# Splitting the adjacency hi/lo staging buffers into half-chunks with four-deep rotation and half-granular semaphores

A Trainium2 kernel in raw Bass, reviewed for correctness before it was run.

## The reference

~~~python
import numpy as np
import jax
import jax.numpy as jnp
def _softmax(x, axis=-1):
    return jax.nn.softmax(x, axis=axis)
def _gelu(x):
    return jax.nn.gelu(x, approximate=True)
def _silu(x):
    return jax.nn.silu(x)
def _sigmoid(x):
    return jax.nn.sigmoid(x)
def _layernorm(x, axis=-1, eps=1e-05):
    m = jnp.mean(x, axis=axis, keepdims=True)
    v = jnp.var(x, axis=axis, keepdims=True)
    return (x - m) / jnp.sqrt(v + eps)
def _scatter_add(tgt, idx, src, axis=0):
    return tgt.at[idx].add(src)
def _segment_sum(src, seg, n):
    return jax.ops.segment_sum(src, seg, n)
kernel_name = 'mk_adj_preln_d2_adj_r2_13609b'
def setup_inputs(seed: int=0):
    np.random.seed(seed)
    _w = jnp.asarray
    def _rec_inputs():
        import jax
        import jax.numpy as jnp
        _gk = jax.random.key(seed)
        x = -6.503e-05 + 0.07158 * jax.random.normal(jax.random.fold_in(_gk, 1), (8192, 128), jnp.float32)
        _w = (1.0 + jnp.arange(8192, dtype=jnp.float32)) ** (-0.5)
        _w = _w / _w.mean()
        _pij = jnp.clip(0.000244141 * _w[:, None] * _w[None, :], 0.0, 1.0)
        _a = jax.random.uniform(jax.random.fold_in(_gk, 2), (8192, 8192)) < _pij
        _a = jnp.logical_or(_a, jnp.eye(8192, dtype=bool))
        _af = _a.astype(jnp.float32)
        _af = _af / jnp.maximum(_af.sum(-1, keepdims=True), 1.0)
        adj = _af
        return (x, adj)
    x, adj = _rec_inputs()
    def _L0_gnn_setup():
        import jax, jax.numpy as jnp
        import numpy as np
        EPS = 1e-05
        MIN_NORM = 1e-15
        def _norm(x):
            return jnp.maximum(jnp.linalg.norm(x, axis=-1, keepdims=True), MIN_NORM)
        def _artanh(x):
            return jnp.arctanh(jnp.clip(x, -1.0 + EPS, 1.0 - EPS))
        def expmap0(u):
            un = _norm(u)
            return jnp.tanh(un) * u / un
        def logmap0(y):
            yn = _norm(y)
            return _artanh(yn) * y / yn
        def mobius_matvec(W, x):
            mx = x @ W
            xn = _norm(x)
            mxn = _norm(mx)
            res = jnp.tanh(mxn / xn * _artanh(xn)) * mx / mxn
            zero = jnp.all(mx == 0.0, axis=-1, keepdims=True)
            return jnp.where(zero, 0.0, res)
        def mobius_scalar_mul(r, x):
            xn = _norm(x)
            return jnp.tanh(r * _artanh(xn)) * x / xn
        def _clamp_abs(x, eps=1e-10):
            return jnp.where(x >= 0.0, jnp.maximum(x, eps), jnp.minimum(x, -eps))
        key = jax.random.key(seed)
        k1, k2, k3 = jax.random.split(key, 3)
        N, D_IN, D_OUT = (4096, 128, 128)
        AVG_DEG = 64.0
        v = 0.1 * jax.random.normal(k1, (N, D_IN), dtype=jnp.float32)
        X = expmap0(v)
        mask = (jax.random.uniform(k2, (N, N)) < AVG_DEG / N).astype(jnp.float32)
        mask = mask + jnp.eye(N, dtype=jnp.float32)
        A_hat = mask / mask.sum(-1, keepdims=True)
        W = jax.random.uniform(k3, (D_IN, D_OUT), dtype=jnp.float32)
        return {'X': X, 'A_hat': A_hat, 'W': W}
    _L0_gnn_all = _L0_gnn_setup()
    _L0_gnn_in = {k: v for k, v in _L0_gnn_all.items() if k in ('W',)}
    del _L0_gnn_all
    def _L1_gnn_setup():
        import jax, jax.numpy as jnp
        import numpy as np
        N = 4096
        D_IN = 128
        D_OUT = 128
        key = jax.random.key(seed)
        k1, k2, k3, k4 = jax.random.split(key, 4)
        x = jax.random.normal(k1, (N, D_IN), dtype=jnp.float32)
        adj = jax.random.uniform(k2, (N, N), dtype=jnp.float32)
        bound = 1.0 / np.sqrt(D_IN)
        W = jax.random.uniform(k3, (D_OUT, D_IN), minval=-bound, maxval=bound, dtype=jnp.float32)
        b = jax.random.uniform(k4, (D_OUT,), minval=-bound, maxval=bound, dtype=jnp.float32)
        return {'x': x, 'adj': adj, 'W': W, 'b': b}
    _L1_gnn_all = _L1_gnn_setup()
    _L1_gnn_in = {k: v for k, v in _L1_gnn_all.items() if k in ('W', 'b')}
    del _L1_gnn_all
    return {'x': x, 'adj': adj, 'L0_gnn_W': _L0_gnn_in['W'], 'L1_gnn_W': _L1_gnn_in['W'], 'L1_gnn_b': _L1_gnn_in['b']}
def reference(x, adj, L0_gnn_W, L1_gnn_W, L1_gnn_b):
    import jax
    import jax.numpy as jnp
    def _L0_gnn_ref(X, A_hat, W):
        import jax, jax.numpy as jnp
        import numpy as np
        EPS = 1e-05
        MIN_NORM = 1e-15
        def _norm(x):
            return jnp.maximum(jnp.linalg.norm(x, axis=-1, keepdims=True), MIN_NORM)
        def _artanh(x):
            return jnp.arctanh(jnp.clip(x, -1.0 + EPS, 1.0 - EPS))
        def expmap0(u):
            un = _norm(u)
            return jnp.tanh(un) * u / un
        def logmap0(y):
            yn = _norm(y)
            return _artanh(yn) * y / yn
        def mobius_matvec(W, x):
            mx = x @ W
            xn = _norm(x)
            mxn = _norm(mx)
            res = jnp.tanh(mxn / xn * _artanh(xn)) * mx / mxn
            zero = jnp.all(mx == 0.0, axis=-1, keepdims=True)
            return jnp.where(zero, 0.0, res)
        def mobius_scalar_mul(r, x):
            xn = _norm(x)
            return jnp.tanh(r * _artanh(xn)) * x / xn
        def _clamp_abs(x, eps=1e-10):
            return jnp.where(x >= 0.0, jnp.maximum(x, eps), jnp.minimum(x, -eps))
        XW = mobius_matvec(W, X)
        sq = jnp.sum(XW * XW, axis=-1, keepdims=True)
        gamma = 2.0 / jnp.maximum(1.0 - sq, EPS)
        nominator = A_hat @ (gamma * XW)
        denominator = _clamp_abs(A_hat @ (gamma - 1.0))
        two_mean = nominator / denominator
        m = mobius_scalar_mul(0.5, two_mean)
        r = A_hat.sum(-1, keepdims=True)
        AXW = mobius_scalar_mul(r, m)
        return expmap0(jax.nn.relu(logmap0(AXW)))
    def _L1_gnn_ref(x, adj, W, b):
        import jax, jax.numpy as jnp
        import numpy as np
        N = 4096
        D_IN = 128
        D_OUT = 128
        rowsum = adj.sum(axis=1)
        d_inv_sqrt = jnp.power(rowsum, -0.5)
        d_inv_sqrt = jnp.where(jnp.isinf(d_inv_sqrt), 0.0, d_inv_sqrt)
        adj_norm = d_inv_sqrt[:, None] * adj * d_inv_sqrt[None, :]
        h = adj_norm @ x
        return h @ W.T + b
    h = jnp.maximum(_layernorm(x, axis=-1), 0.0)
    x = x + _L0_gnn_ref(h, adj, L0_gnn_W)
    h = jnp.maximum(_layernorm(x, axis=-1), 0.0)
    x = x + _L1_gnn_ref(h, adj, L1_gnn_W, L1_gnn_b)
    return x
_drawn_inputs = setup_inputs
def setup_inputs(seed=0):
    import zlib
    import numpy as np
    out = dict(_drawn_inputs(seed))
    spreads = {}
    factors = {}
    for name, (base, spread) in spreads.items():
        noise = np.random.default_rng([zlib.crc32(name.encode()), seed]).standard_normal(out[name].shape)
        drawn = base * np.exp(spread * noise) if base else spread * noise
        out[name] = jnp.asarray(drawn.astype(out[name].dtype))
    for name, factor in factors.items():
        out[name] = (out[name] * factor).astype(out[name].dtype)
    return out
~~~

## The kernel before

This version passed the check below.

~~~python
from contextlib import ExitStack
import numpy as np
import concourse.bass as bass
from concourse import mybir
F32 = mybir.dt.float32
F32R = mybir.dt.float32r
U32 = mybir.dt.uint32
ALU = mybir.AluOpType
ACT = mybir.ActivationFunctionType
P = 128
D = 128
NT = 64
N = P * NT
Q = 4
G = NT // Q
CJ = NT // Q
CHUNK = Q * Q * P
CHUNKS = G * CJ
PAIRS = G // 2
PC = 2 * CJ
PT = 2 * Q
RAW = 4
VW = D + 2
PB = 16
NB = NT // PB
LN_EPS = 1e-5
MIN_NORM = 1e-15
ONE = float(np.float32(1.0 - 1e-5))
CLIP = float(np.arctanh(np.float64(np.float32(ONE))))
def build_program(nc, x, adj, W0, W1T, b1, ident_in, out):
    with ExitStack() as ctx:
        def sb(name, shape, dt=F32):
            return ctx.enter_context(nc.sbuf_tensor(name, shape, dt))
        def sem(name):
            return ctx.enter_context(nc.semaphore(name))
        x_sb = sb("x_sb", [P, NT, D])
        z_sb = sb("z_sb", [P, NT, D])
        v_cat = sb("v_cat", [P, NT, 2 * VW], F32R)
        v_l1 = v_cat[:].rearrange("p t c -> p (t c)")[:, 0:NT * 2 * D].rearrange("p (t c) -> p t c", t=NT)
        raw = sb("raw", [P, RAW, CHUNK])
        hi = sb("hi", [P, 2, CHUNK], F32R)
        lo = sb("lo", [P, 2, CHUNK], F32R)
        featT = sb("featT", [P, 2, Q * P])
        num_lo = sb("num_lo", [P, Q, VW])
        dr = sb("dr", [P, NT, 2])
        w0_sb = sb("w0_sb", [P, D])
        w1t_sb = sb("w1t_sb", [P, D])
        b_sb = sb("b_sb", [P, D])
        ident = sb("ident", [P, P])
        squares = sb("squares", [P, PT, D], mybir.dt.bfloat16)
        held = sb("held", [P, 1])
        dinv = sb("dinv", [P, NT])
        bn6 = sb("bn6", [P, PB, 6])
        mv = sb("mv", [P, 2, PB, 2])
        rstd = sb("rstd", [P, 2, PB])
        sq2 = sb("sq2", [P, 2, 2, PB])
        cols = sb("cols", [P, 24, 2 * PB])
        num = ctx.enter_context(nc.psum_tensor("num", [P, 8, 512], F32))
        x_landed = [sem(f"x_landed{b}") for b in range(NB)]
        consts_landed = sem("consts_landed")
        slot_landed = [sem(f"slot_landed{s}") for s in range(RAW)]
        hi_ready = sem("hi_ready")
        lo_ready = sem("lo_ready")
        chunk_used = sem("chunk_used")
        banks_free = sem("banks_free")
        dve_chain = sem("dve_chain")
        act_chain = sem("act_chain")
        ones_set = sem("ones_set")
        var_ready = sem("var_ready")
        std_ready = sem("std_ready")
        h_ready = sem("h_ready")
        hT_ps = sem("hT_ps")
        hT_ready = sem("hT_ready")
        mx_ready = sem("mx_ready")
        sums_ready = sem("sums_ready")
        norms_ready = sem("norms_ready")
        ln_in = sem("ln_in")
        ln_out = sem("ln_out")
        th_in = sem("th_in")
        th_out = sem("th_out")
        v_ready = sem("v_ready")
        vhi_ready = sem("vhi_ready")
        vlo_ready = sem("vlo_ready")
        numlo_ready = sem("numlo_ready")
        n_norm = sem("n_norm")
        e_ln_in = sem("e_ln_in")
        e_ln_out = sem("e_ln_out")
        u_scale = sem("u_scale")
        u_norm = sem("u_norm")
        e_th_in = sem("e_th_in")
        e_th_out = sem("e_th_out")
        x1_var = sem("x1_var")
        x1_std = sem("x1_std")
        v1_scale = sem("v1_scale")
        v1_ready = sem("v1_ready")
        x1b_ready = sem("x1b_ready")
        v2hi_ready = sem("v2hi_ready")
        v2lo_ready = sem("v2lo_ready")
        agg_ready = sem("agg_ready")
        lin_ready = sem("lin_ready")
        out_ready = sem("out_ready")
        stored = sem("stored")
        x_dram = x.rearrange("(p t) d -> p t d", t=NT)
        out_dram = out.rearrange("(p t) d -> p t d", t=NT)
        block = ctx.enter_context(nc.Block())
        @block.sync
        def _(sp):
            sp.dma_start(x_sb[:, 0:PB, :], x_dram[:, 0:PB, :]).then_inc(x_landed[0], 16)
            for dst, src in ((ident, ident_in), (w0_sb, W0), (w1t_sb, W1T)):
                sp.dma_start(dst[:], src).then_inc(consts_landed, 16)
            sp.dma_start(b_sb[:], b1.rearrange("(o d) -> o d", o=1).to_broadcast([P, D])).then_inc(consts_landed, 16)
            for b in range(1, NB):
                sp.dma_start(x_sb[:, b * PB:(b + 1) * PB, :], x_dram[:, b * PB:(b + 1) * PB, :]).then_inc(x_landed[b], 16)
            def load(c, slot):
                sp.dma_start(raw[:, slot, :], adj[bass.ds(c * P, P), :]).then_inc(slot_landed[slot], 16)
            def store(g):
                sp.wait_ge(out_ready, g + 1)
                sp.dma_start(out_dram[:, bass.ds(g * Q, Q), :], x_sb[:, bass.ds(g * Q, Q), :]).then_inc(stored, 16)
            for s in range(RAW):
                load(s, s)
            with sp.Fori(1, CHUNKS // RAW) as u:
                for s in range(RAW):
                    sp.wait_ge(lo_ready, u * RAW + (s - RAW + 1))
                    load(u * RAW + s, s)
            def pair(p):
                first = isinstance(p, int)
                for k in range(PC):
                    sp.wait_ge(lo_ready, p * PC + (CHUNKS + k - RAW + 1))
                    load(p * PC + k, k % RAW)
                    if k == 10 and not first:
                        store(p * 2 + (-1))
                    if k == 26:
                        store(p * 2)
            pair(0)
            with sp.Fori(1, PAIRS) as p:
                pair(p)
            store(G - 1)
            sp.wait_ge(stored, 16 * G)
        @block.gpsimd
        def _(pool):
            nc.gpsimd.memset(v_cat[:, :, D + 1:D + 2].bitcast(F32), 1.0).then_inc(ones_set, 1)
            nc.gpsimd.memset(v_cat[:, :, VW + D + 1:VW + D + 2].bitcast(F32), 0.0).then_inc(ones_set, 1)
            pool.wait_ge(consts_landed, 64)
            def residual(p):
                pool.wait_ge(v1_ready, p + 1)
                xs = x_sb[:, bass.ds(p * PT, PT), :]
                bias = b_sb[:].rearrange("p (o d) -> p o d", o=1).to_broadcast([P, PT, D])
                nc.gpsimd.tensor_tensor(xs, xs, bias, ALU.add).then_inc(x1b_ready, 1)
            with pool.Fori(0, PAIRS) as p:
                residual(p)
        @block.scalar
        def _(act):
            def std(b):
                act.wait_ge(var_ready, b + 1)
                nc.scalar.activation(rstd[:, b % 2, :], rstd[:, b % 2, :], ACT.Sqrt).then_inc(std_ready, 1)
            def h_norms(b):
                act.wait_ge(h_ready, b + 1)
                for i in range(PB):
                    ins = nc.scalar.activation(lo[:, 0, i * D:(i + 1) * D], z_sb[:, b * PB + i, :], ACT.Square,
                                               accum_out=sq2[:, b % 2, 0, i:i + 1])
                ins.then_inc(act_chain, 1)
            def move_hT(b):
                for q in range(b * Q, b * Q + Q):
                    act.wait_ge(hT_ps, q + 1)
                    if q >= 2:
                        act.wait_ge(mx_ready, q - 1)
                    nc.scalar.activation(featT[:, q % 2, :], num[:, 6 + q % 2, :], ACT.Copy).then_inc(hT_ready, 1)
            def mx_norms(b):
                act.wait_ge(mx_ready, b * Q + Q)
                act.wait_ge(act_chain, 2 * b + 1)
                for i in range(PB):
                    q = b * Q + i // Q
                    ins = nc.scalar.activation(lo[:, 1, i * D:(i + 1) * D], num[:, q % 6, (i % Q) * D:(i % Q + 1) * D], ACT.Square,
                                               accum_out=sq2[:, b % 2, 1, i:i + 1])
                ins.then_inc(act_chain, 1)
                act.wait_ge(act_chain, 2 * b + 2)
                nc.scalar.activation(cols[:, 0, :], sq2[:, b % 2, :, :].rearrange("p a b -> p (a b)"), ACT.Sqrt).then_inc(norms_ready, 1)
            for b in range(NB):
                std(b)
                h_norms(b)
                move_hT(b)
                mx_norms(b)
                act.wait_ge(ln_in, b + 1)
                nc.scalar.activation(cols[:, 5, 0:PB], cols[:, 4, 0:PB], ACT.Ln).then_inc(ln_out, 1)
                act.wait_ge(th_in, b + 1)
                nc.scalar.activation(cols[:, 12, 0:PB], cols[:, 11, 0:PB], ACT.Tanh).then_inc(th_out, 1)
                act.wait_ge(v_ready, b + 1)
                act.wait_ge(ones_set, 2)
                nc.scalar.activation(v_cat[:, b * PB:(b + 1) * PB, 0:D], z_sb[:, b * PB:(b + 1) * PB, :], ACT.Copy)
                nc.scalar.activation(v_cat[:, b * PB:(b + 1) * PB, D], cols[:, 15, 0:PB], ACT.Copy).then_inc(vhi_ready, 1)
            chain0 = 2 * NB
            def split_hi(p, k, done):
                c0 = done + k
                act.wait_ge(slot_landed[k % RAW], p * (PC // RAW * 16) + (16 * (c0 // RAW) + 16))
                if not (isinstance(p, int) and c0 < 2):
                    act.wait_ge(chunk_used, p * PC + (c0 - 1))
                nc.scalar.activation(hi[:, k % 2, :], raw[:, k % RAW, :], ACT.Copy).then_inc(hi_ready, 1)
            def take_num_lo(g, par):
                act.wait_ge(chunk_used, g * CJ + CJ)
                act.wait_ge(banks_free, g + 2)
                nc.scalar.activation(num_lo[:], num[:, 4 * par:4 * par + 4, VW:2 * VW], ACT.Copy).then_inc(numlo_ready, 1)
            def tile_norms(t0, base):
                for i in range(PT):
                    ins = nc.scalar.activation(squares[:, i, :], z_sb[:, bass.ds(t0 + i, 1), :].rearrange("p a b -> p (a b)"), ACT.Square,
                                               accum_out=sq2[:, 0, base, i:i + 1])
                return ins
            def wait_holder():
                nc.scalar.activation(held[:], cols[:, 13, 0:1], ACT.Copy)
            def epilogue_step(k, p):
                t0 = p * PT + (-PT)
                if k == 2:
                    take_num_lo(p * 2 + (-1), 1)
                if k == 3:
                    act.wait_ge(banks_free, p * 2 + 2)
                    tile_norms(t0, 0).then_inc(act_chain, 1)
                    act.wait_ge(act_chain, p * 2 + (chain0 - 1))
                    nc.scalar.activation(cols[:, 0, 0:PT], sq2[:, 0, 0, 0:PT], ACT.Sqrt).then_inc(n_norm, 1)
                if k == 5:
                    act.wait_ge(e_ln_in, p)
                    nc.scalar.activation(cols[:, 5, 0:PT], cols[:, 4, 0:PT], ACT.Ln).then_inc(e_ln_out, 1)
                if k == 7:
                    act.wait_ge(u_scale, p)
                    wait_holder()
                    for i in range(PT):
                        zt = z_sb[:, bass.ds(t0 + i, 1), :].rearrange("p a b -> p (a b)")
                        ins = nc.scalar.activation(zt, zt, ACT.Relu, scale=cols[:, 13, i:i + 1])
                    ins.then_inc(act_chain, 1)
                if k == 8:
                    act.wait_ge(act_chain, p * 2 + chain0)
                    wait_holder()
                    tile_norms(t0, 1).then_inc(u_norm, 1)
                    act.wait_ge(u_norm, p * 2 + (-1))
                    nc.scalar.activation(cols[:, 0, 0:PT], sq2[:, 0, 1, 0:PT], ACT.Sqrt).then_inc(u_norm, 1)
                if k == 9:
                    act.wait_ge(e_th_in, p)
                    nc.scalar.activation(cols[:, 12, 0:PT], cols[:, 11, 0:PT], ACT.Tanh).then_inc(e_th_out, 1)
                if k == 11:
                    act.wait_ge(x1_var, p)
                    nc.scalar.activation(cols[:, 16, 0:2 * PT], cols[:, 16, 0:2 * PT], ACT.Sqrt).then_inc(x1_std, 1)
                if k == 12:
                    act.wait_ge(v1_scale, p)
                    wait_holder()
                    for i in range(PT):
                        zt = z_sb[:, bass.ds(t0 + i, 1), :].rearrange("p a b -> p (a b)")
                        xt = x_sb[:, bass.ds(t0 + i, 1), :].rearrange("p a b -> p (a b)")
                        ins = nc.scalar.activation(zt, xt, ACT.Relu, scale=cols[:, 18, i:i + 1], bias=cols[:, 19, i:i + 1])
                    ins.then_inc(v1_ready, 1)
            def pair0(p):
                first = isinstance(p, int)
                for k in range(PC):
                    split_hi(p, k, 0)
                    if not first:
                        epilogue_step(k, p)
                    if k == CJ + 2:
                        take_num_lo(p * 2, 0)
            pair0(0)
            with act.Fori(1, PAIRS) as p:
                pair0(p)
            def split_v_hi(b):
                act.wait_ge(chunk_used, CHUNKS)
                act.wait_ge(v1_ready, 2 * b + 2)
                nc.scalar.activation(v_l1[:, b * PB:(b + 1) * PB, 0:D], z_sb[:, b * PB:(b + 1) * PB, :], ACT.Copy).then_inc(v2hi_ready, 1)
            def take_agg(g, par):
                act.wait_ge(chunk_used, g * CJ + (CHUNKS + CJ))
                if not (isinstance(g, int) and g < 1):
                    act.wait_ge(lin_ready, g)
                nc.scalar.activation(featT[:, par, :], num[:, par, :], ACT.Copy).then_inc(agg_ready, 1)
            def pair1(p):
                first = isinstance(p, int)
                for k in range(PC):
                    split_hi(p, k, CHUNKS)
                    if first:
                        epilogue_step(k, PAIRS)
                        if k < CJ and k % Q == 1:
                            split_v_hi(k // Q)
                    elif k == 2:
                        take_agg(p * 2 + (-1), 1)
                    if k == CJ + 2:
                        take_agg(p * 2, 0)
            pair1(0)
            with act.Fori(1, PAIRS) as p:
                pair1(p)
            take_agg(G - 1, 1)
        @block.vector
        def _(dve):
            count = [0]
            def link(ins, base=0):
                count[0] += 1
                ins.then_inc(dve_chain, 1)
                dve.wait_ge(dve_chain, base + count[0])
            V = nc.vector
            def artanh_before_ln(z, n, base):
                link(V.tensor_scalar(cols[:, 2, 0:n], z, -1.0, 1.0, ALU.mult, ALU.add), base)
                link(V.reciprocal(cols[:, 3, 0:n], cols[:, 2, 0:n]), base)
                return V.scalar_tensor_tensor(out=cols[:, 4, 0:n], in0=z, scalar=1.0, in1=cols[:, 3, 0:n],
                                              op0=ALU.add, op1=ALU.mult)
            def artanh_series(z, n, base):
                w, s = cols[:, 6, 0:n], cols[:, 7, 0:n]
                V.tensor_scalar(cols[:, 8, 0:n], z, 0.1, None, ALU.is_lt)
                link(V.tensor_tensor(w, z, z, ALU.mult), base)
                link(V.tensor_scalar(s, w, 1.0 / 9, None, ALU.mult), base)
                for c in (1.0 / 7, 1.0 / 5, 1.0 / 3):
                    link(V.scalar_tensor_tensor(out=s, in0=s, scalar=c, in1=w, op0=ALU.add, op1=ALU.mult), base)
                link(V.scalar_tensor_tensor(out=s, in0=s, scalar=1.0, in1=z, op0=ALU.add, op1=ALU.mult), base)
            def artanh_after_ln(n, base, between=lambda: None):
                a = cols[:, 9, 0:n]
                link(V.tensor_scalar(a, cols[:, 5, 0:n], 0.5, None, ALU.mult), base)
                between()
                link(V.copy_predicated(a, cols[:, 8, 0:n].bitcast(U32), cols[:, 7, 0:n]), base)
                return a
            def stats(b):
                dve.wait_ge(x_landed[b], 16)
                for i in range(PB):
                    ins = V.bn_stats(bn6[:, i, :], x_sb[:, b * PB + i, :])
                link(ins)
                for i in range(PB):
                    ins = V.bn_aggr(mv[:, b % 2, i, :], bn6[:, i, :])
                link(ins)
                V.tensor_scalar(rstd[:, b % 2, :], mv[:, b % 2, :, 1], LN_EPS, None, ALU.add).then_inc(var_ready, 1)
            def h_of(b):
                dve.wait_ge(std_ready, b + 1)
                link(V.reciprocal(rstd[:, b % 2, :], rstd[:, b % 2, :]))
                for i in range(PB):
                    ins = V.tensor_scalar(z_sb[:, b * PB + i, :], x_sb[:, b * PB + i, :], mv[:, b % 2, i, 0:1],
                                          rstd[:, b % 2, i:i + 1], ALU.subtract, ALU.mult)
                link(ins)
                zb = z_sb[:, b * PB:(b + 1) * PB, :]
                V.tensor_scalar(zb, zb, 0.0, None, ALU.max).then_inc(h_ready, 1)
            def operand(b):
                n = PB
                dve.wait_ge(norms_ready, b + 1)
                norms = cols[:, 1, :]
                link(V.tensor_scalar(norms, cols[:, 0, :], MIN_NORM, None, ALU.max))
                z = cols[:, 10, 0:n]
                link(V.tensor_scalar(z, norms[:, 0:n], ONE, None, ALU.min))
                artanh_before_ln(z, n, 0).then_inc(ln_in, 1)
                artanh_series(z, n, 0)
                rn = cols[:, 14, :]
                link(V.reciprocal(rn, norms))
                w = cols[:, 11, 0:n]
                link(V.tensor_tensor(w, norms[:, n:2 * n], rn[:, 0:n], ALU.mult))
                dve.wait_ge(ln_out, b + 1)
                a = artanh_after_ln(n, 0)
                V.tensor_tensor(w, w, a, ALU.mult).then_inc(th_in, 1)
                dve.wait_ge(th_out, b + 1)
                c, s, gm = cols[:, 13, 0:n], cols[:, 16, 0:n], cols[:, 17, 0:n]
                link(V.tensor_tensor(c, cols[:, 12, 0:n], rn[:, n:2 * n], ALU.mult))
                link(V.tensor_tensor(s, c, cols[:, 0, n:2 * n], ALU.mult))
                link(V.tensor_tensor(s, s, s, ALU.mult))
                link(V.tensor_scalar(s, s, -1.0, 1.0, ALU.mult, ALU.add))
                link(V.tensor_scalar(s, s, LN_EPS, None, ALU.max))
                link(V.reciprocal(gm, s))
                link(V.scalar_tensor_tensor(out=c, in0=gm, scalar=2.0, in1=c, op0=ALU.mult, op1=ALU.mult))
                V.tensor_scalar(cols[:, 15, 0:n], gm, 2.0, -1.0, ALU.mult, ALU.add)
                for i in range(Q):
                    q = b * Q + i
                    zq = z_sb[:, q * Q:(q + 1) * Q, :]
                    mx = num[:, q % 6, :].rearrange("p (a b) -> p a b", a=Q)
                    cb = cols[:, 13, i * Q:(i + 1) * Q].rearrange("p (a o) -> p a o", o=1).to_broadcast([P, Q, D])
                    ins = V.tensor_tensor(zq, mx, cb, ALU.mult)
                ins.then_inc(v_ready, 1)
                dve.wait_ge(vhi_ready, b + 1)
                vb = v_cat[:, b * PB:(b + 1) * PB, :]
                V.tensor_tensor(vb[:, :, VW:VW + D], z_sb[:, b * PB:(b + 1) * PB, :], vb[:, :, 0:D].bitcast(F32), ALU.subtract)
                V.tensor_tensor(vb[:, :, VW + D], cols[:, 15, 0:n], vb[:, :, D].bitcast(F32), ALU.subtract).then_inc(vlo_ready, 1)
            stats(0)
            h_of(0)
            for b in range(NB):
                if b + 1 < NB:
                    stats(b + 1)
                operand(b)
                if b + 1 < NB:
                    h_of(b + 1)
            dve.wait_ge(vlo_ready, NB)
            V.memset(cols[:, 20, 0:1], 0.0).then_inc(banks_free, 2)
            chain0 = count[0]
            def split_lo(p, k, done):
                dve.wait_ge(hi_ready, p * PC + (done + k + 1))
                V.tensor_tensor(lo[:, k % 2, :], raw[:, k % RAW, :], hi[:, k % 2, :].bitcast(F32), ALU.subtract).then_inc(lo_ready, 1)
            def take_num(g, par):
                dve.wait_ge(numlo_ready, g + 1)
                bank = num[:, 4 * par:4 * par + 4, :]
                V.tensor_tensor(z_sb[:, bass.ds(g * Q, Q), :], bank[:, :, 0:D], num_lo[:, :, 0:D], ALU.add)
                V.tensor_tensor(dr[:, bass.ds(g * Q, Q), :], bank[:, :, D:VW], num_lo[:, :, D:VW], ALU.add).then_inc(banks_free, 1)
            LINKS = 31
            def epilogue_step(k, p):
                n = PT
                base = p * LINKS + (chain0 - LINKS)
                t0 = p * PT + (-PT)
                den = dr[:, bass.ds(t0, n), 0:1].rearrange("p a b -> p (a b)")
                r = dr[:, bass.ds(t0, n), 1:2].rearrange("p a b -> p (a b)")
                z, tn, inv, w = cols[:, 10, 0:n], cols[:, 1, 0:n], cols[:, 14, 0:n], cols[:, 11, 0:n]
                if k == 2:
                    count[0] = 0
                    take_num(p * 2 + (-1), 1)
                if k == 3:
                    dve.wait_ge(banks_free, p * 2 + 2)
                    ge, lt = cols[:, 15, 0:n], cols[:, 16, 0:n]
                    V.tensor_scalar(ge, den, 0.0, None, ALU.is_ge)
                    link(V.tensor_scalar(lt, den, 0.0, None, ALU.is_lt), base)
                    V.scalar_tensor_tensor(out=ge, in0=den, scalar=1e-10, in1=ge, op0=ALU.max, op1=ALU.mult)
                    link(V.scalar_tensor_tensor(out=lt, in0=den, scalar=-1e-10, in1=lt, op0=ALU.min, op1=ALU.mult), base)
                    link(V.tensor_tensor(inv, ge, lt, ALU.add), base)
                    link(V.reciprocal(inv, inv), base)
                if k == 4:
                    dve.wait_ge(n_norm, p)
                    link(V.scalar_tensor_tensor(out=tn, in0=inv, scalar=-1.0, in1=inv, op0=ALU.mult, op1=ALU.max), base)
                    link(V.tensor_tensor(tn, tn, cols[:, 0, 0:n], ALU.mult), base)
                    link(V.tensor_scalar(tn, tn, MIN_NORM, None, ALU.max), base)
                    link(V.tensor_scalar(z, tn, ONE, None, ALU.min), base)
                    artanh_before_ln(z, n, base).then_inc(e_ln_in, 1)
                if k == 5:
                    artanh_series(z, n, base)
                    link(V.reciprocal(tn, tn), base)
                    link(V.tensor_tensor(inv, inv, tn, ALU.mult), base)
                if k == 6:
                    dve.wait_ge(e_ln_out, p)
                    a = artanh_after_ln(n, base, lambda: V.tensor_scalar(w, r, 0.5, None, ALU.mult))
                    link(V.tensor_tensor(w, w, a, ALU.mult), base)
                    link(V.tensor_scalar(w, w, CLIP, -CLIP, ALU.min, ALU.max), base)
                    V.tensor_tensor(cols[:, 13, 0:n], w, inv, ALU.mult).then_inc(u_scale, 1)
                if k == 8:
                    dve.wait_ge(u_norm, p * 2)
                    V.tensor_scalar(w, cols[:, 0, 0:n], MIN_NORM, None, ALU.max).then_inc(e_th_in, 1)
                if k == 9:
                    dve.wait_ge(e_th_in, p)
                    link(V.reciprocal(cols[:, 15, 0:n], w), base)
                    dve.wait_ge(e_th_out, p)
                    link(V.tensor_tensor(cols[:, 15, 0:n], cols[:, 15, 0:n], cols[:, 12, 0:n], ALU.mult), base)
                    for i in range(n):
                        xt = x_sb[:, bass.ds(t0 + i, 1), :].rearrange("p a b -> p (a b)")
                        zt = z_sb[:, bass.ds(t0 + i, 1), :].rearrange("p a b -> p (a b)")
                        ins = V.scalar_tensor_tensor(out=xt, in0=zt, scalar=cols[:, 15, i:i + 1], in1=xt, op0=ALU.mult, op1=ALU.add)
                    link(ins, base)
                if k == 10:
                    for i in range(n):
                        ins = V.bn_stats(bn6[:, i, :], x_sb[:, bass.ds(t0 + i, 1), :].rearrange("p a b -> p (a b)"))
                    link(ins, base)
                    zero = cols[:, 15, 0:n]
                    V.tensor_scalar(zero, r, 0.0, None, ALU.is_equal)
                    for i in range(n):
                        ins = V.bn_aggr(mv[:, 0, i, :], bn6[:, i, :])
                    link(ins, base)
                    V.tensor_scalar(cols[:, 16, 0:n], mv[:, 0, 0:n, 1], LN_EPS, None, ALU.add)
                    link(V.tensor_tensor(cols[:, 16, n:2 * n], r, zero, ALU.add), base)
                    V.tensor_scalar(cols[:, 17, 0:n], zero, -1.0, 1.0, ALU.mult, ALU.add).then_inc(x1_var, 1)
                if k == 11:
                    dve.wait_ge(x1_std, p)
                    link(V.reciprocal(cols[:, 16, 0:2 * n], cols[:, 16, 0:2 * n]), base)
                    dt = dinv[:, bass.ds(t0, n)]
                    link(V.tensor_tensor(dt, cols[:, 16, n:2 * n], cols[:, 17, 0:n], ALU.mult), base)
                    link(V.tensor_tensor(cols[:, 18, 0:n], cols[:, 16, 0:n], dt, ALU.mult), base)
                    V.scalar_tensor_tensor(out=cols[:, 19, 0:n], in0=mv[:, 0, 0:n, 0], scalar=-1.0, in1=cols[:, 18, 0:n],
                                           op0=ALU.mult, op1=ALU.mult).then_inc(v1_scale, 1)
                    assert count[0] == LINKS
            def pair0(p):
                first = isinstance(p, int)
                for k in range(PC):
                    split_lo(p, k, 0)
                    if not first:
                        epilogue_step(k, p)
                    if k == CJ + 2:
                        take_num(p * 2, 0)
            pair0(0)
            with dve.Fori(1, PAIRS) as p:
                pair0(p)
            def split_v_lo(b):
                dve.wait_ge(v2hi_ready, b + 1)
                vb = v_l1[:, b * PB:(b + 1) * PB, :]
                V.tensor_tensor(vb[:, :, D:2 * D], z_sb[:, b * PB:(b + 1) * PB, :], vb[:, :, 0:D].bitcast(F32), ALU.subtract).then_inc(v2lo_ready, 1)
            def output(g, par):
                dve.wait_ge(lin_ready, g + 1)
                for q in range(Q):
                    xt = x_sb[:, bass.ds(g * Q + q, 1), :].rearrange("p a b -> p (a b)")
                    ins = V.scalar_tensor_tensor(out=xt, in0=num[:, 2 + par, q * D:(q + 1) * D], scalar=dinv[:, bass.ds(g * Q + q, 1)],
                                                 in1=xt, op0=ALU.mult, op1=ALU.add)
                ins.then_inc(out_ready, 1)
            def pair1(p):
                first = isinstance(p, int)
                for k in range(PC):
                    split_lo(p, k, CHUNKS)
                    if first:
                        epilogue_step(k, PAIRS)
                        if k < CJ and k % Q == 1:
                            split_v_lo(k // Q)
                        if k == CJ:
                            dve.wait_ge(x1b_ready, PAIRS)
                    elif k == 4:
                        output(p * 2 + (-1), 1)
                    if k == CJ + 4:
                        output(p * 2, 0)
            pair1(0)
            with dve.Fori(1, PAIRS) as p:
                pair1(p)
            output(G - 1, 1)
        @block.tensor
        def _(pe):
            pe.wait_ge(consts_landed, 64)
            for q in range(G):
                b = q // Q
                pe.wait_ge(h_ready, b + 1)
                if q >= 2:
                    pe.wait_ge(hT_ready, q - 1)
                for i in range(Q):
                    ins = nc.tensor.transpose(num[:, 6 + q % 2, i * P:(i + 1) * P], z_sb[:, q * Q + i, :], ident[:])
                ins.then_inc(hT_ps, 1)
                pe.wait_ge(hT_ready, q + 1)
                if q >= 6:
                    pe.wait_ge(v_ready, (q - 6) // Q + 1)
                for i in range(Q):
                    ins = nc.tensor.matmul(num[:, q % 6, i * D:(i + 1) * D], featT[:, q % 2, i * P:(i + 1) * P], w0_sb[:], start=True, stop=True)
                ins.then_inc(mx_ready, 1)
            pe.wait_ge(vlo_ready, NB)
            def chunk0(par, s, quad, value, first, last):
                pe.wait_ge(lo_ready, value)
                for jq in range(Q):
                    v = v_cat[:, bass.ds(quad * Q + jq, 1), :].rearrange("p a b -> p (a b)")
                    for q in range(Q):
                        at = slice((jq * Q + q) * P, (jq * Q + q + 1) * P)
                        nc.tensor.matmul(num[:, 4 * par + q, 0:2 * VW], hi[:, s, at], v, start=first and jq == 0, stop=False, skip_group_check=True)
                        ins = nc.tensor.matmul(num[:, 4 * par + q, 0:VW], lo[:, s, at], v[:, 0:VW], start=False, stop=last and jq == Q - 1, skip_group_check=True)
                ins.then_inc(chunk_used, 1)
            with pe.Fori(0, PAIRS) as p:
                for par in range(2):
                    pe.wait_ge(banks_free, p * 2 + (par + 1))
                    for s in range(2):
                        chunk0(par, s, s, p * PC + (par * CJ + s + 1), s == 0, False)
                    with pe.Fori(1, CJ // 2) as u:
                        for s in range(2):
                            chunk0(par, s, u * 2 + s, p * PC + u * 2 + (par * CJ + s + 1), False, False)
            def linear(g, par):
                pe.wait_ge(agg_ready, g + 1)
                if not (isinstance(g, int) and g < 1):
                    pe.wait_ge(out_ready, g)
                for q in range(Q):
                    ins = nc.tensor.matmul(num[:, 2 + par, q * D:(q + 1) * D], featT[:, par, q * P:(q + 1) * P], w1t_sb[:], start=True, stop=True)
                ins.then_inc(lin_ready, 1)
            def pair1(p):
                first = isinstance(p, int)
                for par in range(2):
                    if first:
                        pe.wait_ge(banks_free, G + 1)
                    else:
                        pe.wait_ge(agg_ready, p * 2 + (par - 1))
                    for k in range(CJ):
                        pe.wait_ge(lo_ready, p * PC + (CHUNKS + par * CJ + k + 1))
                        if first and par == 0 and k % Q == 0:
                            pe.wait_ge(v2lo_ready, k // Q + 1)
                        acc = num[:, par, :]
                        for jq in range(Q):
                            v = v_l1[:, k * Q + jq, :]
                            at = slice(jq * Q * P, (jq + 1) * Q * P)
                            nc.tensor.matmul(acc, v[:, 0:D], hi[:, k % 2, at], start=k == 0 and jq == 0, stop=False, skip_group_check=True)
                            nc.tensor.matmul(acc, v[:, 0:D], lo[:, k % 2, at], start=False, stop=False, skip_group_check=True)
                            ins = nc.tensor.matmul(acc, v[:, D:2 * D], hi[:, k % 2, at], start=False, stop=k == CJ - 1 and jq == Q - 1, skip_group_check=True)
                        ins.then_inc(chunk_used, 1)
                        if k == 3 and not (first and par == 0):
                            linear(p * 2 + (par - 1), 1 - par)
            pair1(0)
            with pe.Fori(1, PAIRS) as p:
                pair1(p)
            linear(G - 1, 1)
def kernel(x, adj, L0_gnn_W, L1_gnn_W, L1_gnn_b):
    import concourse.bacc as _bacc
    from concourse.bass_utils import run_bass_kernel_spmd as _run
    a = np.asarray(adj).reshape(P, G, Q, P, CJ, Q).transpose(1, 4, 3, 5, 2, 0)
    arrays = {
        "x": np.ascontiguousarray(x),
        "adj": np.ascontiguousarray(a).reshape(CHUNKS * P, CHUNK),
        "W0": np.ascontiguousarray(L0_gnn_W),
        "W1T": np.ascontiguousarray(np.asarray(L1_gnn_W).T),
        "b1": np.ascontiguousarray(L1_gnn_b),
        "identity": np.eye(P, dtype=np.float32),
    }
    nc = _bacc.Bacc("TRN2", target_bir_lowering=False, num_devices=1)
    args = [nc.dram_tensor(n, v.shape, mybir.dt.from_np(v.dtype), kind="ExternalInput").ap() for n, v in arrays.items()]
    args.append(nc.dram_tensor("out", (N, D), F32, kind="ExternalOutput").ap())
    build_program(nc, *args)
    r = _run(nc, [arrays], core_ids=[0])
    return r.results[0]["out"]
~~~

## The change

The kernel splits each adjacency chunk into a rounded F32R part and a remainder before the tensor engine consumes them. This version cuts every 2048-column chunk into two 1024-column halves and rotates `hi` and `lo` through four half-size buffers instead of two full ones, in the same SBUF space. `hi_ready`, `lo_ready` and the renamed `half_used` now count halves. ScalarE, VectorE and TensorE can therefore hand work over at a finer grain, and matmuls start as soon as the first half of a chunk is ready.

~~~diff
--- before.py
+++ after.py
@@ -19,8 +19,10 @@
 PAIRS = G // 2
 PC = 2 * CJ
 PT = 2 * Q
 RAW = 4
+HALF = CHUNK // 2
+BUF = 4
 VW = D + 2
 PB = 16
 NB = NT // PB
 LN_EPS = 1e-5
@@ -37,10 +39,10 @@
         z_sb = sb("z_sb", [P, NT, D])
         v_cat = sb("v_cat", [P, NT, 2 * VW], F32R)
         v_l1 = v_cat[:].rearrange("p t c -> p (t c)")[:, 0:NT * 2 * D].rearrange("p (t c) -> p t c", t=NT)
         raw = sb("raw", [P, RAW, CHUNK])
-        hi = sb("hi", [P, 2, CHUNK], F32R)
-        lo = sb("lo", [P, 2, CHUNK], F32R)
+        hi = sb("hi", [P, BUF, HALF], F32R)
+        lo = sb("lo", [P, BUF, HALF], F32R)
         featT = sb("featT", [P, 2, Q * P])
         num_lo = sb("num_lo", [P, Q, VW])
         dr = sb("dr", [P, NT, 2])
         w0_sb = sb("w0_sb", [P, D])
@@ -60,9 +62,9 @@
         consts_landed = sem("consts_landed")
         slot_landed = [sem(f"slot_landed{s}") for s in range(RAW)]
         hi_ready = sem("hi_ready")
         lo_ready = sem("lo_ready")
-        chunk_used = sem("chunk_used")
+        half_used = sem("half_used")
         banks_free = sem("banks_free")
         dve_chain = sem("dve_chain")
         act_chain = sem("act_chain")
         ones_set = sem("ones_set")
@@ -119,14 +121,14 @@
             for s in range(RAW):
                 load(s, s)
             with sp.Fori(1, CHUNKS // RAW) as u:
                 for s in range(RAW):
-                    sp.wait_ge(lo_ready, u * RAW + (s - RAW + 1))
+                    sp.wait_ge(lo_ready, u * (2 * RAW) + 2 * (s - RAW + 1))
                     load(u * RAW + s, s)
             def pair(p):
                 first = isinstance(p, int)
                 for k in range(PC):
-                    sp.wait_ge(lo_ready, p * PC + (CHUNKS + k - RAW + 1))
+                    sp.wait_ge(lo_ready, p * (2 * PC) + 2 * (CHUNKS + k - RAW + 1))
                     load(p * PC + k, k % RAW)
                     if k == 10 and not first:
                         store(p * 2 + (-1))
                     if k == 26:
@@ -149,15 +151,16 @@
             with pool.Fori(0, PAIRS) as p:
                 residual(p)
         @block.scalar
         def _(act):
+            spare = lo[:].rearrange("p b n -> p (b n)").rearrange("p (s i d) -> p s i d", s=2, i=PB)
             def std(b):
                 act.wait_ge(var_ready, b + 1)
                 nc.scalar.activation(rstd[:, b % 2, :], rstd[:, b % 2, :], ACT.Sqrt).then_inc(std_ready, 1)
             def h_norms(b):
                 act.wait_ge(h_ready, b + 1)
                 for i in range(PB):
-                    ins = nc.scalar.activation(lo[:, 0, i * D:(i + 1) * D], z_sb[:, b * PB + i, :], ACT.Square,
+                    ins = nc.scalar.activation(spare[:, 0, i, :], z_sb[:, b * PB + i, :], ACT.Square,
                                                accum_out=sq2[:, b % 2, 0, i:i + 1])
                 ins.then_inc(act_chain, 1)
             def move_hT(b):
                 for q in range(b * Q, b * Q + Q):
@@ -169,9 +172,9 @@
                 act.wait_ge(mx_ready, b * Q + Q)
                 act.wait_ge(act_chain, 2 * b + 1)
                 for i in range(PB):
                     q = b * Q + i // Q
-                    ins = nc.scalar.activation(lo[:, 1, i * D:(i + 1) * D], num[:, q % 6, (i % Q) * D:(i % Q + 1) * D], ACT.Square,
+                    ins = nc.scalar.activation(spare[:, 1, i, :], num[:, q % 6, (i % Q) * D:(i % Q + 1) * D], ACT.Square,
                                                accum_out=sq2[:, b % 2, 1, i:i + 1])
                 ins.then_inc(act_chain, 1)
                 act.wait_ge(act_chain, 2 * b + 2)
                 nc.scalar.activation(cols[:, 0, :], sq2[:, b % 2, :, :].rearrange("p a b -> p (a b)"), ACT.Sqrt).then_inc(norms_ready, 1)
@@ -191,13 +194,15 @@
             chain0 = 2 * NB
             def split_hi(p, k, done):
                 c0 = done + k
                 act.wait_ge(slot_landed[k % RAW], p * (PC // RAW * 16) + (16 * (c0 // RAW) + 16))
-                if not (isinstance(p, int) and c0 < 2):
-                    act.wait_ge(chunk_used, p * PC + (c0 - 1))
-                nc.scalar.activation(hi[:, k % 2, :], raw[:, k % RAW, :], ACT.Copy).then_inc(hi_ready, 1)
+                for h in range(2):
+                    n0 = 2 * c0 + h
+                    if not (isinstance(p, int) and n0 < BUF):
+                        act.wait_ge(half_used, p * (2 * PC) + (n0 - BUF + 1))
+                    nc.scalar.activation(hi[:, n0 % BUF, :], raw[:, k % RAW, h * HALF:(h + 1) * HALF], ACT.Copy).then_inc(hi_ready, 1)
             def take_num_lo(g, par):
-                act.wait_ge(chunk_used, g * CJ + CJ)
+                act.wait_ge(half_used, g * (2 * CJ) + 2 * CJ)
                 act.wait_ge(banks_free, g + 2)
                 nc.scalar.activation(num_lo[:], num[:, 4 * par:4 * par + 4, VW:2 * VW], ACT.Copy).then_inc(numlo_ready, 1)
             def tile_norms(t0, base):
                 for i in range(PT):
@@ -256,13 +261,13 @@
             pair0(0)
             with act.Fori(1, PAIRS) as p:
                 pair0(p)
             def split_v_hi(b):
-                act.wait_ge(chunk_used, CHUNKS)
+                act.wait_ge(half_used, 2 * CHUNKS)
                 act.wait_ge(v1_ready, 2 * b + 2)
                 nc.scalar.activation(v_l1[:, b * PB:(b + 1) * PB, 0:D], z_sb[:, b * PB:(b + 1) * PB, :], ACT.Copy).then_inc(v2hi_ready, 1)
             def take_agg(g, par):
-                act.wait_ge(chunk_used, g * CJ + (CHUNKS + CJ))
+                act.wait_ge(half_used, g * (2 * CJ) + 2 * (CHUNKS + CJ))
                 if not (isinstance(g, int) and g < 1):
                     act.wait_ge(lin_ready, g)
                 nc.scalar.activation(featT[:, par, :], num[:, par, :], ACT.Copy).then_inc(agg_ready, 1)
             def pair1(p):
@@ -374,10 +379,13 @@
             dve.wait_ge(vlo_ready, NB)
             V.memset(cols[:, 20, 0:1], 0.0).then_inc(banks_free, 2)
             chain0 = count[0]
             def split_lo(p, k, done):
-                dve.wait_ge(hi_ready, p * PC + (done + k + 1))
-                V.tensor_tensor(lo[:, k % 2, :], raw[:, k % RAW, :], hi[:, k % 2, :].bitcast(F32), ALU.subtract).then_inc(lo_ready, 1)
+                for h in range(2):
+                    n0 = 2 * (done + k) + h
+                    dve.wait_ge(hi_ready, p * (2 * PC) + (n0 + 1))
+                    V.tensor_tensor(lo[:, n0 % BUF, :], raw[:, k % RAW, h * HALF:(h + 1) * HALF],
+                                    hi[:, n0 % BUF, :].bitcast(F32), ALU.subtract).then_inc(lo_ready, 1)
             def take_num(g, par):
                 dve.wait_ge(numlo_ready, g + 1)
                 bank = num[:, 4 * par:4 * par + 4, :]
                 V.tensor_tensor(z_sb[:, bass.ds(g * Q, Q), :], bank[:, :, 0:D], num_lo[:, :, 0:D], ALU.add)
@@ -511,24 +519,26 @@
                     ins = nc.tensor.matmul(num[:, q % 6, i * D:(i + 1) * D], featT[:, q % 2, i * P:(i + 1) * P], w0_sb[:], start=True, stop=True)
                 ins.then_inc(mx_ready, 1)
             pe.wait_ge(vlo_ready, NB)
             def chunk0(par, s, quad, value, first, last):
-                pe.wait_ge(lo_ready, value)
-                for jq in range(Q):
-                    v = v_cat[:, bass.ds(quad * Q + jq, 1), :].rearrange("p a b -> p (a b)")
-                    for q in range(Q):
-                        at = slice((jq * Q + q) * P, (jq * Q + q + 1) * P)
-                        nc.tensor.matmul(num[:, 4 * par + q, 0:2 * VW], hi[:, s, at], v, start=first and jq == 0, stop=False, skip_group_check=True)
-                        ins = nc.tensor.matmul(num[:, 4 * par + q, 0:VW], lo[:, s, at], v[:, 0:VW], start=False, stop=last and jq == Q - 1, skip_group_check=True)
-                ins.then_inc(chunk_used, 1)
+                for h in range(2):
+                    pe.wait_ge(lo_ready, value + h)
+                    buf = 2 * s + h
+                    for j in range(2):
+                        v = v_cat[:, bass.ds(quad * Q + (2 * h + j), 1), :].rearrange("p a b -> p (a b)")
+                        for q in range(Q):
+                            at = slice((j * Q + q) * P, (j * Q + q + 1) * P)
+                            nc.tensor.matmul(num[:, 4 * par + q, 0:2 * VW], hi[:, buf, at], v, start=first and h + j == 0, stop=False, skip_group_check=True)
+                            ins = nc.tensor.matmul(num[:, 4 * par + q, 0:VW], lo[:, buf, at], v[:, 0:VW], start=False, stop=last and h + j == 2, skip_group_check=True)
+                    ins.then_inc(half_used, 1)
             with pe.Fori(0, PAIRS) as p:
                 for par in range(2):
                     pe.wait_ge(banks_free, p * 2 + (par + 1))
                     for s in range(2):
-                        chunk0(par, s, s, p * PC + (par * CJ + s + 1), s == 0, False)
+                        chunk0(par, s, s, p * (2 * PC) + (2 * (par * CJ + s) + 1), s == 0, False)
                     with pe.Fori(1, CJ // 2) as u:
                         for s in range(2):
-                            chunk0(par, s, u * 2 + s, p * PC + u * 2 + (par * CJ + s + 1), False, False)
+                            chunk0(par, s, u * 2 + s, p * (2 * PC) + u * 4 + (2 * (par * CJ + s) + 1), False, False)
             def linear(g, par):
                 pe.wait_ge(agg_ready, g + 1)
                 if not (isinstance(g, int) and g < 1):
                     pe.wait_ge(out_ready, g)
@@ -542,19 +552,21 @@
                         pe.wait_ge(banks_free, G + 1)
                     else:
                         pe.wait_ge(agg_ready, p * 2 + (par - 1))
                     for k in range(CJ):
-                        pe.wait_ge(lo_ready, p * PC + (CHUNKS + par * CJ + k + 1))
                         if first and par == 0 and k % Q == 0:
                             pe.wait_ge(v2lo_ready, k // Q + 1)
                         acc = num[:, par, :]
-                        for jq in range(Q):
-                            v = v_l1[:, k * Q + jq, :]
-                            at = slice(jq * Q * P, (jq + 1) * Q * P)
-                            nc.tensor.matmul(acc, v[:, 0:D], hi[:, k % 2, at], start=k == 0 and jq == 0, stop=False, skip_group_check=True)
-                            nc.tensor.matmul(acc, v[:, 0:D], lo[:, k % 2, at], start=False, stop=False, skip_group_check=True)
-                            ins = nc.tensor.matmul(acc, v[:, D:2 * D], hi[:, k % 2, at], start=False, stop=k == CJ - 1 and jq == Q - 1, skip_group_check=True)
-                        ins.then_inc(chunk_used, 1)
+                        for h in range(2):
+                            n0 = 2 * (CHUNKS + par * CJ + k) + h
+                            pe.wait_ge(lo_ready, p * (2 * PC) + (n0 + 1))
+                            for j in range(2):
+                                v = v_l1[:, k * Q + 2 * h + j, :]
+                                at = slice(j * Q * P, (j + 1) * Q * P)
+                                nc.tensor.matmul(acc, v[:, 0:D], hi[:, n0 % BUF, at], start=k + h + j == 0, stop=False, skip_group_check=True)
+                                nc.tensor.matmul(acc, v[:, 0:D], lo[:, n0 % BUF, at], start=False, stop=False, skip_group_check=True)
+                                ins = nc.tensor.matmul(acc, v[:, D:2 * D], hi[:, n0 % BUF, at], start=False, stop=k == CJ - 1 and h + j == 2, skip_group_check=True)
+                            ins.then_inc(half_used, 1)
                         if k == 3 and not (first and par == 0):
                             linear(p * 2 + (par - 1), 1 - par)
             pair1(0)
             with pe.Fori(1, PAIRS) as p:
~~~

## The check

The check is the build for the chip, then a run in the instruction-level simulator with its race detector on. The run must end, and the outputs must be finite and agree with the reference within bounds. The ways it can end:

A. it passes
B. a data race: two accesses to the same memory (SBUF, PSUM or DRAM) that nothing orders, a PSUM bank conflict among them
C. a semaphore race: a wait that different increments can meet, or an increment or clear that is not ordered with a wait and can change what the wait sees
D. deadlock or hang: instructions wait on each other for ever, whether the build finds the cycle, the simulator stops, or the run times out
E. NaN or inf turns up in an output or on the way
F. wrong values: finite, but they differ from the reference by more than the check allows
G. a read of memory that was never written or still holds another tile's data, or an access out of bounds
H. the build refuses the kernel: no space, an operand or instruction that the hardware rules do not allow, or a check of the builder such as low-precision accumulation
I. the chip stops the program with an error

## The review, before the run

**Constants.** `CHUNK` is 2048, `HALF` is 1024, `BUF` is 4, `CHUNKS` is 256, `PC` is 32 and `CJ` is 16. Half n of chunk c is n = 2c + h. There are 512 halves per pass and 1024 in total.

**`hi`, ACT to DVE and PE.** `split_hi` writes slot `n0 % BUF` after `half_used >= p*64 + n0 - 3`, which means half n-4 is consumed. Only halves 0 to 3 of the first pass skip the wait. In `pair1(0)`, `n0` starts at 512, so nothing is skipped there. PE can consume half n-4 only after `lo_ready` passes it, so DVE's read of the old `hi` is covered too.

**`lo`, DVE to PE.** `split_lo` waits `hi_ready >= p*64 + n0 + 1`. Through ACT this carries the same `half_used` condition, so the old `lo` slot is free.

**PE counts, first pass.** `value` is `p*64 + u*4 + 2*(par*16+s) + 1`, and the wait is `value + h`. With c = 32p + 16par + 2u + s this equals 2c + h + 1. `buf = 2*s + h` equals n % 4, because `PC`, `CJ` and 2u are even. The peeled chunks with `quad = s` match u = 0.

**PE counts, second pass.** The wait is `p*64 + n0 + 1`, and `n0 % 4` is 2(k%2) + h. Both agree with the writers.

**`half_used`.** PE adds one on the last matmul of each half, and matmuls finish in order. `take_num_lo` waits 32g + 32, `split_v_hi` waits 512, and `take_agg` waits 512 + 32g + 32. Each is exactly twice the old count. No `chunk_used` wait or increment remains.

**Raw slots.** SP reloads chunk c at `lo_ready >= 2(c-3)`, so both halves of chunk c-4 have been subtracted. Each subtraction waited for its ACT copy, so ACT's read is done as well. The `slot_landed` arithmetic is unchanged and is waited once, before both halves.

**Indices and flags.** The feature row is `quad*Q + 2h + j`, so jq = 2h + j. Inside a half the columns start at `(j*Q+q)*P` in the first pass and `j*Q*P` in the second, with a maximum end of 1024. `h + j == 0` selects only the first jq and `h + j == 2` only the last. Each accumulation group therefore has one start, and the summation order is unchanged.

**Deadlock.** After both halves of chunk k, ACT has required chunks through k-2 to be used, as before. The tightest place is `pair1(0)`, where the `v2lo_ready` wait now precedes the `lo_ready` wait.
- At k = 0, PE needs `split_v_lo(0)`, which DVE reaches after halves 512 to 515. Those need `half_used` of at most 512, which the first pass supplies.
- At k = 4, PE needs `split_v_lo(1)`, which follows chunk 5's halves 522 and 523. These need 519 and 520, exactly what PE has after k = 3. There is no cycle.
- `split_v_hi(3)` at k = 13 needs `v1_ready >= 8`, set at k = 12.
- `linear` at k = 3 of par = 1 needs `take_agg` at ACT's k = 18, which requires only 34 halves of that pair. PE has supplied them.

**PSUM.** Banks, `banks_free`, `agg_ready`, `lin_ready` and `out_ready` are unchanged.

**Scratch alias.** `spare` views 4 × 1024 elements as [2, 16, 128], the same addresses as before. ACT's writes there are ordered before DVE's `lo` writes through `act_chain`, `norms_ready` and `hi_ready`.

**Build.** SBUF size is the same. Negative offsets such as `p*64 - 3` follow the earlier `c0 - 1` form. The largest new count is 1024, below the 2048 that `slot_landed` already reaches. More register-valued waits per loop body add slight allocation risk.

**Least trusted place.** The reordered `v2lo_ready` wait in `pair1(0)` has no spare half at k = 4, but the numbers close.

A 92%, B 2%, C 1%, D 2%, E 0.5%, F 1%, G 0.5%, H 1%, I 0%.

Forecast: A

## The result

The version passed the check.

## Why

The pass fits the code: the new half numbering n = 2c + h was applied consistently on all four engines.

**Buffer reuse.** ACT overwrites `hi` slot `n0 % BUF` only after `act.wait_ge(half_used, p * (2 * PC) + (n0 - BUF + 1))`. That means halves up to n-4 are used, and n-4 is the last tenant of the slot. DVE's write of `lo` is covered through ACT, because `split_lo` waits for the `hi_ready` that follows. DVE's read of the old `hi` is covered because PE cannot use a half before its `lo_ready`. With `n0 - BUF` in the wait, ACT could rewrite a slot that PE still reads, which would be a data race (not run).

**One increment per half.** `ins.then_inc(half_used, 1)` sits on the last matmul of a half. The Trainium skill's page on TensorE states that matmuls start and complete in program order, so that one increment covers all reads of the half.

**PE's computed wait.** In the inner loop, `p * (2 * PC) + u * 4 + (2 * (par * CJ + s) + 1)` plus `h` equals 2c + h + 1 for c = 32p + 16par + 2u + s. Had `u * 2` stayed, PE could start before the half was written (not run). `buf = 2 * s + h` agrees with `n0 % BUF` because 32, 16 and 2u are all even.

**Raw reload.** SP waits for 2(c-3) before it loads chunk c. That is both halves of chunk c-4, whose raw slot is being refilled.

**Drains of accumulated banks.** Most of the rescaled drain waits are already implied by ACT's own order. At k = 18 the second half of `split_hi` has waited for 64p + 34, while `take_num_lo(p * 2, 0)` needs 64p + 32. At k = 2 the figures are 64p + 2 against 64p. The second pass is the same with 512 added.

The exception is the final `take_agg(G - 1, 1)`. It needs 1024, while ACT's last `split_hi` waited only for 1020. A missed factor of two in `g * (2 * CJ)` would give 784 and let ACT read bank 1 while PE still adds to it (not run).

**Waits on the second operand.** In `pair1(0)` PE meets `v2lo_ready` at k = 0, 4, 8 and 12. The producer needs ACT through k = 1, 5, 9 and 13, hence `half_used` of 512, 520, 528 and 536. PE has supplied exactly 512, 520, 528 and 536 by then. The margin is zero, but it is met, and it is the same margin in chunks as in the earlier version.

**Arithmetic.** Feature index, column slices and the start/stop tests select the same products in the same order, so values should not move.

The evidence is a single pass. No run with a part removed is shown, and nothing shows whether the finer hand-over saves time.

## On a chip

The change rests on matmuls completing in order, which the Trainium skill's page on TensorE reports from traces. Nothing shown tells how the F32R rounding of the `hi` copies behaves on a chip, nor whether the finer hand-over is faster there.

## The review in hindsight

The forecast was right. The step that decided it was expressing every wait in the half number n = 2c + h and checking each writer's slot against each reader's, across both passes.

The place it trusted least was a weak choice. The `v2lo_ready` wait moved ahead of `lo_ready`, but PE does nothing between the two waits, so their order cannot matter, and the zero margin at k = 4 existed before the change. It also worked out only k = 0 and k = 4, plus the `v1_ready` condition at k = 13. The half counts at k = 8 and k = 12 close the same way, at 528 and 536.

It checked the rescaled drain waits as exact doublings, which is correct. It did not notice that ACT's program order already implies nearly all of them. The last `take_agg(G - 1, 1)` is the one that truly depends on its own number, 1024 against 1020, and it deserved the closest reading.

## What to carry to other kernels

When a hand-over is cut into smaller pieces, give each piece one global number and rewrite every producer slot, consumer slot and wait in that number, including the loop-variable coefficients. Check that the buffer index computed from local loop variables agrees with the global number modulo the depth. Then ask which waits are already implied by earlier waits on the same engine; those that are not, often the drain after the last trip, are where a wait left too low can do damage, while a wait set too high can hang wherever it stands.
